# A change to a kernel

A Trainium2 kernel in raw Bass. Each change is traced through the code before it is run; then its result is given, and at the end why.

## The inputs

From the reference program:

~~~python
kernel_name = 'mk_gnn_preln_d1_gnn_r8_1ac952'
~~~

The reference program's inputs, by name, type and shape:

~~~text
x: float32 [6250, 128]
src: int32 [206250]
dst: int32 [206250]
edge_attr_50: float32 [206250, 50]
L0_gnn_fw1: float32 [50, 128]
L0_gnn_fb1: float32 [128]
L0_gnn_fw2: float32 [128, 128]
L0_gnn_fb2: float32 [128]
L0_gnn_aw1: float32 [128, 128]
L0_gnn_ab1: float32 [128]
L0_gnn_aw2: float32 [128, 128]
L0_gnn_ab2: float32 [128]
L0_gnn_ow1: float32 [128, 128]
L0_gnn_ob1: float32 [128]
L0_gnn_ow2: float32 [128, 128]
L0_gnn_ob2: float32 [128]
~~~

## The kernel

This version passes the check below. Parts that the changes do not touch are left out, as marked.

~~~python
import numpy as np
import concourse.bass as bass
from concourse import mybir
from contextlib import ExitStack
P = 128
F = 128
NG = 50
N_NODES = 6250
N_EDGES = 206250
NODE_TILES = -(-N_NODES // P)
CH = 7
N_CHUNKS = NODE_TILES // CH
CHC = CH * P
STAT_PARTS = ((0, 3), (3, N_CHUNKS))
TPG = 4
GC = TPG * P
L = 2 * TPG
PAIR_EDGES = L * P
PAIRS = -(-N_EDGES // PAIR_EDGES)
EDGE_TILES = PAIRS * L
SLOTS = 4
PARTS = ((0, 2), (2, 4))
EARLY_PAIRS = 6
MAIN_PAIRS = PAIRS - EARLY_PAIRS
MAIN_TILES = MAIN_PAIRS * L
TURNS = MAIN_PAIRS // SLOTS
WIN = 64
AGG = N_NODES + WIN
R_WINDOWS = 14
RW = AGG // R_WINDOWS
EPS = 1e-5
assert NODE_TILES == N_CHUNKS * CH and MAIN_PAIRS == TURNS * SLOTS and AGG == R_WINDOWS * RW
LEGS, LEG_TURNS = N_CHUNKS - 2, 8
LAST = ((3, 3), (3, 4), (3, 5))
REST_OUT = NODE_TILES - LEGS * CH - sum(t for _, t in LAST)
OUTPUTS = LEGS + 1 + len(LAST)
assert EARLY_PAIRS == LEGS + 1 and 0 < REST_OUT <= CH
assert LEGS * LEG_TURNS + sum(n for n, _ in LAST) == TURNS
def last_starts():
    turn, tile = LEGS * LEG_TURNS, LEGS * CH + REST_OUT
    for turns, tiles in LAST:
        yield turn, turns, tile, tiles
# ... lines 43 to 63 stand in the diff
    f32, i32, bf16 = mybir.dt.float32, mybir.dt.int32, mybir.dt.bfloat16
    ALU, ACT, AX = mybir.AluOpType, mybir.ActivationFunctionType, mybir.AxisListType
    table = nc.dram_tensor("node_table", [NODE_TILES * P, F], f32).ap()
    x_tiles = x.rearrange("(t p) f -> p t f", p=P)
    out_tiles = out.rearrange("(t p) f -> p t f", p=P)
    table_tiles = table.rearrange("(t p) f -> p t f", p=P)
    with ExitStack() as ctx:
        def sb(name, shape, dt=f32):
            return ctx.enter_context(nc.sbuf_tensor(name, shape, dt))
        def sem(name):
            return ctx.enter_context(nc.semaphore(name))
        ident = sb("ident", [P, P])
        ones = sb("ones", [P, P])
# ... lines 77 to 83 stand in the diff
        fb2_rest = sb("fb2_rest", [P, 2, F])
        fb2_rows = sb("fb2_rows", [P, TPG, F], bf16)
        xs = sb("xs", [P, NODE_TILES, F])
        hs = sb("hs", [P, 2, CH, F])
        hT = sb("hT", [P, CHC])
        mid = sb("mid", [P, CHC])
        res = sb("res", [P, CH, F])
        stats = sb("stats", [P, NODE_TILES, 6])
# ... lines 92 to 113 stand in the diff
        same, same_last = (spare[:, EDGE_TILES + i * (EDGE_TILES // 2):EDGE_TILES + (i + 1) * (EDGE_TILES // 2)].bitcast(bf16)
                           for i in range(2))
        low, high, least, fit = (spare[:, 2 * EDGE_TILES + i * PAIRS:2 * EDGE_TILES + (i + 1) * PAIRS] for i in range(4))
        r_src = sb("r_src", [P, 1], i32)
        r_x = xg[:, 0, 0, :]
        r_all = xg[:, 1:, :, :].rearrange("p s j f -> p (s j f)")
        r_dst = r_all[:, 0:EDGE_TILES]
        r_dst_i = msg[:, 1, :, :, :].rearrange("p b j f -> p (b j f)").bitcast(i32)[:, 0:EDGE_TILES]
        r_msg_s = msg[:, 0, 0, 0, :]
# ... lines 123 to 133 stand in the diff
            sem(n) for n in ("s_pool", "s_set", "s_base", "s_rel", "s_cover", "s_left"))
        s_fb2, s_step, s_var, s_std, s_rstd = (sem(n) for n in ("s_fb2", "s_step", "s_var", "s_std", "s_rstd"))
        s_h, s_hx, s_tr, s_hT, s_l1, s_mid, s_l2, s_res = (
            sem(n) for n in ("s_h", "s_hx", "s_tr", "s_hT", "s_l1", "s_mid", "s_l2", "s_res"))
        s_tab, s_out, s_xs = sem("s_tab"), sem("s_out"), sem("s_xs")
        src_in, e_src_in = sem("src_in"), sem("e_src_in")
# ... lines 140 to 152 stand in the diff
        a_l1, a_mid, a_l2, a_res, a_out = (sem(n) for n in ("a_l1", "a_mid", "a_l2", "a_res", "a_out"))
        def edges_left(eng):
            eng.wait_ge(s_left, 1)
            return eng.value_load(n_left[0:1, 0:1], min_val=0, max_val=(EDGE_TILES + PAIRS) * P)
        block = ctx.enter_context(nc.Block())
        @block.sync
        def _(sp):
            sp.dma_start(src[:, MAIN_TILES:EDGE_TILES], src_t[:, MAIN_TILES:EDGE_TILES]).then_inc(e_src_in, 16)
# ... lines 161 to 193 stand in the diff
            pool.iota(iota[:, :], pattern=[[1, RW]], base=0, channel_multiplier=0,
                      allow_small_or_imprecise_dtypes=True).then_inc(s_pool, 1)
            pool.wait_ge(s_pool, 2)
            pool.affine_select(out=ident[:, :], in_=ident[:, :], compare_op=ALU.not_equal, fill=1.0, base=0,
                               pattern=[[-1, P]], channel_multiplier=1).then_inc(s_pool, 1)
            pool.wait_ge(s_pool, 3)
            pool.wait_ge(e_src_in, 16)
            for t in range(EARLY_PAIRS * L):
                pool.indirect_dma_start(e_x[:, t, :], None, x[:, :],
                                        bass.IndirectOffsetOnAxis(ap=src[:, MAIN_TILES + t:MAIN_TILES + t + 1], axis=0))\
                    .then_inc(e_gathered[t // L], 16)
            pool.wait_ge(src_in, 16)
            pool.wait_ge(s_cover, 3)
            pool.wait_ge(s_tab, 16 * run(N_CHUNKS - 1))
            for q in range(MAIN_PAIRS):
                for h in range(2):
                    if q >= SLOTS:
                        pool.wait_ge(msg_done, run(2 * (q - SLOTS) + h))
                    for j in range(TPG * h, TPG * h + TPG):
                        pool.indirect_dma_start(xg[:, q % SLOTS, j, :], None, table[:, :],
                                                bass.IndirectOffsetOnAxis(ap=src[:, q * L + j:q * L + j + 1], axis=0))\
                            .then_inc(gathered[q % SLOTS][h], 16)
            n = edges_left(pool)
            with pool.If(n > 0):
                with pool.Fori(0, EDGE_TILES) as t:
                    pool.wait_ge(r_in, t * 32 + 32)
                    pool.wait_ge(r_msg, t + 1)
                    pool.sem_inc(r_taken, 1)
                    pool.indirect_dma_start(r_x, None, table[:, :],
                                            bass.IndirectOffsetOnAxis(ap=r_src[:, 0:1], axis=0)).then_inc(r_gat, 16)
        @block.scalar
        def _(act):
            for name, a in (("aw1_s", aw1), ("aw2_s", aw2)):
                act.dma_start(w[name][:, :], a).then_inc(s_node_wts, 16)
            for i, b in enumerate((fb2, ab2, ob2)):
# ... lines 229 to 235 stand in the diff
            def deviations(k):
                act.wait_ge(s_var, k + 1)
                m = moments[:, 2, STAT_PARTS[k][0] * CH:STAT_PARTS[k][1] * CH]
                act.activation(m, m, ACT.Sqrt).then_inc(s_std, 1)
            def relu_ln(c, b):
                act.wait_ge(s_tr, run(c, 2))
                act.wait_ge(s_hx, run(c, 2))
                for j in range(CH):
                    t = c * CH + j
# ... lines 245 to 254 stand in the diff
            act.wait_ge(s_rstd, 1)
            relu_ln(0, 0)
            relu_ln(1, 1)
            deviations(1)
            act.wait_ge(s_cols, 48)
            act.activation(warm[:, :], cols[:, 0:1], ACT.Silu)
            act.wait_ge(s_rstd, 2)
            with act.Fori(0, N_CHUNKS // 2 - 1) as pair:
                for k in range(2):
                    silu_mid(2 * pair + k, CHC, 1)
                    relu_ln(2 * pair + (k + 2), k)
            silu_mid(N_CHUNKS - 3, CHC, 1)
            relu_ln(N_CHUNKS - 1, 0)
            silu_mid(N_CHUNKS - 2, CHC, 1)
# ... lines 269 to 281 stand in the diff
                    t = e * TPG + j
                    i = act.activation(hs[:, h, j, :], e_x[:, bass.ds(t, 1), :].rearrange("p o f -> p (o f)"),
                                       ACT.Relu, bias=e_moments[:, 3, bass.ds(t, 1)],
                                       scale=e_moments[:, 2, bass.ds(t, 1)])
                i.then_inc(s_h, 1)
# ... lines 287 to 312 stand in the diff
                    act.dma_start(out_tiles[:, bass.ds(c * CH, CH), :], res[:, :, :]).then_inc(a_out, 16)
                act.wait_ge(a_out, 16 * run(N_CHUNKS - 1))
        @block.vector
        def _(dve):
            for ahead in (s_hT, s_hx, s_res, a_res, msg_done, red_done, win_added, e_msg_done):
                dve.sem_inc(ahead, AHEAD)
            step = [0]
            def moments_of(st, m):
                def link(i):
                    step[0] += 1
                    i.then_inc(s_step, 1)
                    dve.wait_ge(s_step, step[0])
# ... lines 325 to 327 left out
                link(dve.tensor_tensor(m[:, 1, :], m[:, 1, :], m[:, 1, :], ALU.mult))
                link(dve.scalar_tensor_tensor(out=m[:, 2, :], in0=m[:, 1, :], scalar=F / 4.0, in1=m[:, 2, :],
                                              op0=ALU.mult, op1=ALU.add))
                dve.tensor_scalar(m[:, 2, :], m[:, 2, :], 1.0 / F, EPS, ALU.mult, ALU.add).then_inc(s_var, 1)
            def scales_of(m, n_std):
# ... lines 333 to 336 left out
                dve.scalar_tensor_tensor(out=m[:, 3, :], in0=m[:, 0, :], scalar=-0.5, in1=m[:, 2, :],
                                         op0=ALU.mult, op1=ALU.mult).then_inc(s_rstd, 1)
            def transposed(c):
                dve.wait_ge(s_tr, run(c))
                dve.wait_ge(s_l1, run(c, 1))
                dve.tensor_copy(hT[:, :], tr_ps[:, 0:CHC]).then_inc(s_hT, 1)
            def add_h(c, b):
                dve.wait_ge(s_h, run(c))
                xc = xs[:, bass.ds(c * CH, CH), :]
# ... lines 346 to 350 left out
            for (a, node), (b, _) in zip(CHECKPOINTS, CHECKPOINTS[1:] + [(PAIRS, 0)]):
                i = dve.memset(least[:, a:b], float(node))
            i.then_inc(s_set, 1)
            for k, (first, last) in enumerate(STAT_PARTS):
                for c in range(first, last):
# ... lines 356 to 363 left out
                part = moments[:, :, first * CH:last * CH]
                moments_of(stats[:, first * CH:last * CH, :], part)
                scales_of(part, k + 1)
            def add_bias(c):
                dve.wait_ge(s_l2, run(c))
                dve.wait_ge(s_tab, run(c, 1) * 16)
                dve.tensor_tensor(res[:, :, :], l2_ps[:, 0:CHC].rearrange("p (t f) -> p t f", f=F),
                                  rows[:, 1:2, :].to_broadcast([P, CH, F]), ALU.add).then_inc(s_res, 1)
            dve.wait_ge(s_rows, 48)
            add_h(0, 0)
            with dve.Fori(0, (N_CHUNKS - 1) // 2) as pair:
# ... lines 375 to 379 left out
            def by_row(t):
                return t.rearrange("p (q j) -> p q j", j=L)
            flat = "p q o -> p (q o)"
            d_first, d_last = by_row(dst_i)[:, :, 0:1], by_row(dst_i)[:, :, L - 1:L]
            bases = misc_ps[:, 0:PAIRS]
# ... lines 385 to 388 left out
            dve.tensor_tensor(by_row(same), by_row(dst_i), d_first.to_broadcast([P, PAIRS, L]),
                              ALU.is_equal).then_inc(s_cover, 1)
            dve.tensor_tensor(by_row(same_last), by_row(dst_i), d_last.to_broadcast([P, PAIRS, L]),
# ... lines 392 to 405 left out
            for i in range(3):
                dve.tensor_copy(fb2_rows[32 * i:32 * i + 1, :, :],
                                fb2_part[32 * i:32 * i + 1, i:i + 1, :].to_broadcast([1, TPG, F])).then_inc(s_fb2, 1)
            dve.wait_ge(s_cover, 4)
            dve.tensor_scalar(other[:, :], same, -1.0, 1.0, ALU.mult, ALU.add)
# ... lines 411 to 418 left out
            dve.reduce_sum(n_well[:, 0:1], same, AX.X).then_inc(s_cover, 1)
            dve.wait_ge(s_cover, 7)
            dve.scalar_tensor_tensor(out=fit, in0=low, scalar=0.0, in1=fit, op0=ALU.is_ge, op1=ALU.mult).then_inc(s_cover, 1)
            dve.wait_ge(s_cover, 10)
            dve.scalar_tensor_tensor(out=fit, in0=high, scalar=float(WIN), in1=fit, op0=ALU.is_lt,
                                     op1=ALU.mult).then_inc(s_cover, 1)
            dve.wait_ge(s_cover, 11)
            dve.reduce_sum(n_well[:, 1:2], fit, AX.X).then_inc(s_cover, 1)
# ... lines 427 to 429 left out
            dve.tensor_scalar(n_left[:, :], left_ps, -1.0, float((EDGE_TILES + PAIRS) * P), ALU.mult,
                              ALU.add).then_inc(s_left, 1)
            for t in range(EARLY_PAIRS * L):
                if t % L == 0:
                    dve.wait_ge(e_gathered[t // L], 16 * L)
# ... lines 435 to 437 left out
            dve.wait_ge(s_step, step[0])
            moments_of(stats[:, 0:EARLY_PAIRS * L, :], e_moments)
            scales_of(e_moments, 3)
            dve.wait_ge(s_hx, run(N_CHUNKS - 1))
            dve.wait_ge(s_pool, 3)
            dve.wait_ge(s_set, 2)
            dve.wait_ge(s_rel, 2)
            dve.wait_ge(s_tab, 16 * run(N_CHUNKS - 1))
            def one_hot_first(b, q, signal):
                dve.tensor_tensor(onehot[:, b, 0, :], iota[:, 0:WIN],
                                  ends[:, 0, bass.ds(q, 1)].to_broadcast([P, WIN]), ALU.is_equal).then_inc(signal, 1)
# ... lines 449 to 461 stand in the diff
                dve.tensor_tensor(window, window, sum_ps[b][:, 0:WIN], ALU.add).then_inc(signal, 1)
            def add_main(q, b):
# ... lines 464 to 474 stand in the diff
                        dve.tensor_tensor(msg[:, b, 0, TPG * h:TPG * h + TPG, :].rearrange("p j f -> p (j f)"), fil_ps[h],
                                          xg[:, s, TPG * h:TPG * h + TPG, :].rearrange("p j f -> p (j f)"),
# ... lines 477 to 490 stand in the diff
                    e = 2 * r + h
                    dve.wait_ge(s_tr, run(e) + N_CHUNKS)
                    dve.wait_ge(s_l1, run(mlp + h, 1))
                    dve.tensor_copy(hT[:, 0:GC], e_tr_ps).then_inc(s_hT, 1)
                    if h == 0:
                        dve.wait_ge(e_oh_zero, r + 1)
                        one_hot_last(0, r + MAIN_PAIRS, e_oh_done)
                    e_rows = e_x[:, bass.ds(r * L + h * TPG, TPG), :]
                    dve.wait_ge(s_l2, run(mlp + h))
                    dve.tensor_tensor(e_rows, e_l2_ps.rearrange("p (j f) -> p j f", f=F),
                                      rows[:, 1:2, :].to_broadcast([P, TPG, F]), ALU.add).then_inc(s_res, 1)
                    dve.wait_ge(s_res, run(mlp + h))
                    dve.wait_ge(e_fil_done, run(e))
# ... lines 504 to 512 stand in the diff
            def output(first, n, k, pairs, earlies, mlp):
                xc = xs[:, bass.ds(first, n), :]
                dve.tensor_tensor(xc, xc, rows[:, 2:3, :].to_broadcast([P, n, F]), ALU.add).then_inc(s_xs, 1)
                dve.wait_ge(s_l2, run(mlp))
                dve.wait_ge(s_out, run(k, 1) * 16)
                dve.wait_ge(s_xs, k + 1)
                dve.tensor_tensor(res[:, 0:n, :], l2_ps[:, 0:n * P].rearrange("p (t f) -> p t f", f=F), xc,
                                  ALU.add).then_inc(s_res, 1)
            main_part(dve, turn, early, output)
            n = edges_left(dve)
            with dve.If(n > 0):
                dve.wait_ge(win_added, run(MAIN_PAIRS - 1))
                dve.wait_ge(s_out, 16 * run(OUTPUTS - 1))
                dve.sem_inc(r_msg, 1)
                dve.sem_inc(r_win, 1)
# ... lines 528 to 531 left out
                with dve.Fori(0, EDGE_TILES) as t:
# ... lines 533 to 535 left out
                    dve.tensor_tensor(r_msg_s, fil_ps[0][:, 0:P], r_x, ALU.mult).then_inc(r_msg, 1)
                    for k in range(R_WINDOWS):
                        dve.wait_ge(r_win, t * R_WINDOWS + (k + 1))
                        dve.tensor_scalar(r_onehot, iota[:, :], float(k * RW), r_dst[:, bass.ds(t, 1)],
                                          ALU.add, ALU.is_equal).then_inc(r_one, 1)
                        dve.wait_ge(r_win, t * R_WINDOWS + (k + 2))
                        dve.tensor_tensor(agg[:, k * RW:(k + 1) * RW], agg[:, k * RW:(k + 1) * RW], sum_ps[0][:, 0:RW],
                                          ALU.add).then_inc(r_add, 1)
                        dve.wait_ge(r_add, t * R_WINDOWS + (k + 1))
                with dve.Fori(0, N_CHUNKS) as c:
                    dve.wait_ge(a_l2, run(c))
                    dve.wait_ge(a_out, run(c, 1) * 16)
                    dve.tensor_tensor(res[:, :, :], l2_ps[:, 0:CHC].rearrange("p (t f) -> p t f", f=F),
                                      xs[:, bass.ds(c * CH, CH), :], ALU.add).then_inc(a_res, 1)
        @block.tensor
        def _(pe):
            def transposes(to, b, n_tiles):
                for j in range(n_tiles):
                    i = pe.transpose(to[:, j * P:(j + 1) * P], hs[:, b, j, :], ident[:, :])
                i.then_inc(s_tr, 1)
            def layer1(source, n_tiles, weights, summed):
                for a in range(0, n_tiles * P, GC):
                    b = min(a + GC, n_tiles * P)
                    i = pe.matmul(l1_ps[:, a:b], weights, source(a, b), start=True, stop=True)
                i.then_inc(summed, 1)
            def layer2(to, n_tiles, weights, summed):
                for j in range(n_tiles):
                    i = pe.matmul(to[:, j * P:(j + 1) * P], mid[:, j * P:(j + 1) * P], weights, start=True, stop=True)
                i.then_inc(summed, 1)
            def node_transposes(c, b):
                pe.wait_ge(s_h, run(c))
                pe.wait_ge(s_hT, run(c, 1))
                transposes(tr_ps, b, CH)
            def node_layer1(c):
                pe.wait_ge(s_hT, run(c))
                pe.wait_ge(s_mid, run(c, 1))
                layer1(lambda a, b: hT[:, a:b], CH, w["aw1_s"][:, :], s_l1)
            def node_layer2(c):
# ... lines 574 to 582 stand in the diff
            node_transposes(0, 0)
            with pe.Fori(0, (N_CHUNKS - 1) // 2) as pair:
                for k in range(2):
                    node_layer1(2 * pair + k)
                    node_transposes(2 * pair + (k + 1), (k + 1) % 2)
                    node_layer2(2 * pair + k)
            node_layer1(N_CHUNKS - 1)
            node_layer2(N_CHUNKS - 1)
            pe.wait_ge(s_set, 1)
            pe.wait_ge(s_base, 1)
# ... lines 593 to 645 stand in the diff
                def first_layer(h):
# ... lines 647 to 661 stand in the diff
                    if h == 0:
# ... lines 663 to 669 stand in the diff
                pe.wait_ge(e_added, earlies)
                pe.wait_ge(s_mid, run(mlp, 1))
                layer1(lambda a, b: agg[:, bass.ds(first * P + a, b - a)], n, w["ow1_s"][:, :], s_l1)
                pe.wait_ge(s_mid, run(mlp))
                pe.wait_ge(s_res, run(mlp, 1))
                layer2(l2_ps, n, w["ow2_s"][:, :], s_l2)
                pe.wait_ge(s_res, run(mlp))
            main_part(pe, turn, early, output)
            n = edges_left(pe)
# ... lines 679 to 685 stand in the diff
                    pe.matmul(fil_ps[0][:, 0:P], hid[:, 0, 0:P], w["fw2_s"][:, :], start=True, stop=False)
                    pe.matmul(fil_ps[0][:, 0:P], ones_b[:, :], fb2_rows[:, 0, :], start=False, stop=True)\
                        .then_inc(r_fil, 1)
                    for k in range(R_WINDOWS):
                        pe.wait_ge(r_one, t * R_WINDOWS + (k + 1))
                        pe.matmul(sum_ps[0][:, 0:RW], r_msg_s, r_onehot, start=True, stop=True).then_inc(r_win, 1)
                pe.wait_ge(r_add, EDGE_TILES * R_WINDOWS)
                with pe.Fori(0, N_CHUNKS) as c:
                    pe.wait_ge(a_mid, run(c, 1))
                    layer1(lambda a, b: agg[:, bass.ds(c * CHC + a, b - a)], CH, w["ow1_s"][:, :], a_l1)
                    pe.wait_ge(a_mid, run(c))
                    pe.wait_ge(a_res, run(c, 1))
                    layer2(l2_ps, CH, w["ow2_s"][:, :], a_l2)
_W = ["fw1", "fb1", "fw2", "fb2", "aw1", "ab1", "aw2", "ab2", "ow1", "ob1", "ow2", "ob2"]
def kernel(x, src, dst, edge_attr_50, **weights):
    import concourse.bacc as bacc
    from concourse.bass_utils import run_bass_kernel_spmd
    pad = EDGE_TILES * P - N_EDGES
    src_p = np.concatenate([np.asarray(src), np.zeros(pad, np.asarray(src).dtype)])
    dst_p = np.concatenate([np.asarray(dst), np.full(pad, N_NODES, np.asarray(dst).dtype)])
    features = np.zeros((EDGE_TILES * P, NG), np.asarray(edge_attr_50).dtype)
    features[:N_EDGES] = np.asarray(edge_attr_50)
    xp = np.zeros((NODE_TILES * P, F), np.asarray(x).dtype)
    xp[:N_NODES] = np.asarray(x)
    arrays = {
# ... lines 711 to 717 stand in the diff
    nc = bacc.Bacc("TRN2", target_bir_lowering=False, num_devices=1)
    args = [nc.dram_tensor("in_" + n, a.shape, mybir.dt.from_np(a.dtype), kind="ExternalInput").ap()
            for n, a in arrays.items()]
    out = nc.dram_tensor("out", (NODE_TILES * P, F), mybir.dt.float32, kind="ExternalOutput").ap()
    gnn_layer(nc, *args, out)
    r = run_bass_kernel_spmd(nc, [{"in_" + n: a for n, a in arrays.items()}], core_ids=[0])
    return r.results[0]["out"][:N_NODES]
~~~

## The check

Each version is built for the chip and then run in the instruction-level simulator with its race detector on. The run must end, and the outputs must be finite and agree with the reference within bounds. A version can fail by a data race, a semaphore race, a deadlock, NaN or inf, wrong values, a read of memory that it has not written, or a refusal by the build. The simulator fills memory that was never written with NaN and refuses most reads of bytes that still belong to an earlier tile. The race detector takes semaphore waits and drains, with what follows from them, as order. Queue order serves between TensorE's matmuls and transposes, except in the row-tile case below; on another engine it does not order a compute instruction's write after an earlier compute instruction's read, whatever the distance. It also counts as data races, when nothing orders them, two engines on one PSUM bank and 32-partition quadrant, reads included; two matmuls from different row tiles of one tiling mode into one bank and quadrant; and two Pool instructions in which different Q7 cores both read or both write the same 16 partitions, the cores being counted from each operand's start partition. A wait on an engine's compute instruction covers its earlier compute instructions. Most reads of SBUF or PSUM bytes last written under another tensor's name are refused, padding included.

## Change 1, to the kernel above

~~~diff
--- before.py
+++ after.py
@@ -43,21 +43,28 @@
         turn, tile = turn + turns, tile + tiles
 CHECKPOINTS = [((c + 1) * LEG_TURNS * SLOTS, (c + 1) * CHC) for c in range(LEGS - 1)] + \
     [(turn * SLOTS, tile * P) for turn, _, tile, _ in last_starts()]
+def run_of_turns(eng, turn, first_turn, turns):
+    turn(first_turn, True, False)
+    if turns > 3:
+        with eng.Fori(1, turns - 1) as t:
+            turn(first_turn + t, False, False)
+    else:
+        for t in range(1, turns - 1):
+            turn(first_turn + t, False, False)
+    turn(first_turn + (turns - 1), False, True)
 def main_part(eng, turn, early, output):
     early(0, N_CHUNKS)
     with eng.Fori(0, LEGS) as leg:
-        with eng.Fori(0, LEG_TURNS) as t:
-            turn(leg * LEG_TURNS + t)
+        run_of_turns(eng, turn, leg * LEG_TURNS, LEG_TURNS)
         early(leg + 1, leg * 3 + (N_CHUNKS + 2))
         output(leg * CH, CH, leg, leg * (LEG_TURNS * SLOTS) + LEG_TURNS * SLOTS, leg + 2, leg * 3 + (N_CHUNKS + 4))
     mlp = N_CHUNKS + 2 + 3 * LEGS
     output(LEGS * CH, REST_OUT, LEGS, LEGS * LEG_TURNS * SLOTS, EARLY_PAIRS, mlp)
     for k, (first_turn, turns, first, tiles) in enumerate(last_starts()):
-        with eng.Fori(0, turns) as t:
-            turn(t + first_turn)
+        run_of_turns(eng, turn, first_turn, turns)
         output(first, tiles, LEGS + 1 + k, (first_turn + turns) * SLOTS, EARLY_PAIRS, mlp + 1 + k)
-AHEAD = 2
-HID_AHEAD = 2 * SLOTS
+AHEAD = 4
+HALF = 64
 def run(c, d=0):
     return c + (1 + AHEAD - d)
 def gnn_layer(nc, x, src_t, dst_t, attr_t, fw1, fb1, fw2, fb2, aw1, ab1, aw2, ab2, ow1, ob1, ow2, ob2, out):
@@ -77,7 +84,8 @@
         ones_b = sb("ones_b", [P, P], bf16)
         iota = sb("iota", [P, RW])
         w = {n: sb(n, [a.shape[0], F]) for n, a in
-             (("fw1_s", fw1), ("fw2_s", fw2), ("aw1_s", aw1), ("aw2_s", aw2), ("ow1_s", ow1), ("ow2_s", ow2))}
+             (("fw2_s", fw2), ("aw1_s", aw1), ("aw2_s", aw2), ("ow1_s", ow1), ("ow2_s", ow2))}
+        fw1_s = sb("fw1_s", [P, F])
         cols = sb("cols", [P, 3])
         rows = sb("rows", [P, 3, F])
         fb2_part = sb("fb2_part", [P, 3, F], bf16)
@@ -92,22 +100,22 @@
         moments = sb("moments", [P, 4, NODE_TILES])
         agg = sb("agg", [P, AGG])
         src = sb("src", [P, EDGE_TILES], i32)
-        other = sb("other", [P, EDGE_TILES], bf16)
+        other = sb("other", [P, EDGE_TILES])
         base_i = sb("base_i", [1, PAIRS], i32)
         ends = sb("ends", [P, 2, PAIRS])
         first_dst = sb("first_dst", [1, PAIRS])
         n_well = sb("n_well", [P, 2])
         n_all = sb("n_all", [P, 1])
         n_left = sb("n_left", [P, 1], i32)
-        attr = sb("attr", [NG, SLOTS * PAIR_EDGES])
+        attr = sb("attr", [P, SLOTS * GC])
         xg = sb("xg", [P, SLOTS, L, F])
-        hid = sb("hid", [P, 3, GC])
+        hid = sb("hid", [P, 4, GC])
         msg = sb("msg", [P, 2, 2, L, F])
-        sums = sb("sums", [P, 2, 2, F])
-        onehot = sb("onehot", [P, 2, 2, WIN])
+        sums = sb("sums", [P, SLOTS, 2, F])
+        onehot = sb("onehot", [P, SLOTS, 2, WIN])
         e_x = sb("e_x", [P, EARLY_PAIRS * L, F])
         e_moments = sb("e_moments", [P, 4, EARLY_PAIRS * L])
-        e_attr = sb("e_attr", [NG, PAIR_EDGES])
+        e_attr = sb("e_attr", [P, GC])
         warm = sb("warm", [P, 1])
         spare = msg[:, :, :, :, :].rearrange("p a b j f -> p (a b j f)")
         dst_i = spare[:, 0:EDGE_TILES].bitcast(i32)
@@ -123,11 +131,12 @@
         r_onehot = msg[:, 0, 1, :, :].rearrange("p j f -> p (j f)")[:, 0:RW]
         banks = [ctx.enter_context(nc.psum_tensor(f"banks{i}", [P, 1024], f32)) for i in range(4)]
         bank = [banks[i // 2][:, 512 * (i % 2):512 * (i % 2) + 512] for i in range(8)]
-        hid_ps, fil_ps, sum_ps = bank[0:2], bank[3:5], bank[6:8]
+        hid_ps, fil_ps, sum_ps = (bank[0:2], bank[2:4]), bank[4:6], bank[6:8]
         l1_ps, tr_ps, l2_ps, misc_ps = banks
         left_ps = sum_ps[1][:, 0:1]
-        e_hid_ps, e_fil_ps = bank[2], bank[5]
-        e_l1_ps, e_tr_ps, e_l2_ps = bank[0], bank[3], bank[4]
+        r_hid_ps = bank[0][:, 0:P]
+        e_hid_ps, e_fil_ps = bank[0:2], bank[4]
+        e_l1_ps, e_tr_ps, e_l2_ps = bank[2], bank[3], bank[5]
         s_node_wts, s_wts, s_cols, s_rows, s_dst = (sem(n) for n in ("s_node_wts", "s_wts", "s_cols", "s_rows", "s_dst"))
         s_x = [sem(f"s_x{i}") for i in range(N_CHUNKS)]
         s_pool, s_set, s_base, s_rel, s_cover, s_left = (
@@ -140,13 +149,13 @@
         attr_in = [sem("attr_in_a"), sem("attr_in_b")]
         gathered = [[sem(f"gathered{s}{h}") for h in range(2)] for s in range(SLOTS)]
         e_gathered = [sem(f"e_gathered{r}") for r in range(EARLY_PAIRS)]
-        hid_sum, hid_done, fil_done, oh_zero, oh_done, msg_done, masked, red_done, win_done, win_added = (
-            sem(n) for n in ("hid_sum", "hid_done", "fil_done", "oh_zero", "oh_done", "msg_done", "masked", "red_done",
-                             "win_done", "win_added"))
-        e_attr_in, e_hid_sum, e_hid_done, e_fil_done, e_oh_zero, e_oh_done, e_msg_done, e_masked, e_red_done, \
-            e_win_done, e_added = (
+        hid_sum, hid_done, fil_done, oh_zero, oh_done, msg_done, masked, tot_done, red_done, win_done, win_added = (
+            sem(n) for n in ("hid_sum", "hid_done", "fil_done", "oh_zero", "oh_done", "msg_done", "masked", "tot_done",
+                             "red_done", "win_done", "win_added"))
+        e_attr_in, e_hid_sum, e_hid_done, e_fil_done, e_oh_zero, e_oh_done, e_msg_done, e_masked, \
+            e_tot_done, e_red_done, e_win_done, e_added = (
                 sem(n) for n in ("e_attr_in", "e_hid_sum", "e_hid_done", "e_fil_done", "e_oh_zero", "e_oh_done",
-                                 "e_msg_done", "e_masked", "e_red_done", "e_win_done", "e_added"))
+                                 "e_msg_done", "e_masked", "e_tot_done", "e_red_done", "e_win_done", "e_added"))
         r_din, r_key, r_in, r_gat, r_l1, r_hid, r_fil, r_msg, r_one, r_win, r_add, r_taken = (
             sem(n) for n in ("r_din", "r_key", "r_in", "r_gat", "r_l1", "r_hid", "r_fil", "r_msg", "r_one", "r_win",
                              "r_add", "r_taken"))
@@ -161,33 +170,43 @@
             for c in range(N_CHUNKS):
                 sp.dma_start(xs[:, c * CH:(c + 1) * CH, :], x_tiles[:, c * CH:(c + 1) * CH, :]).then_inc(s_x[c], 16)
             sp.dma_start(dst_i, dst_t).then_inc(s_dst, 16)
-            for name, a in (("fw1_s", fw1), ("fw2_s", fw2), ("ow1_s", ow1), ("ow2_s", ow2)):
+            for name, a in (("fw2_s", fw2), ("ow1_s", ow1), ("ow2_s", ow2)):
                 sp.dma_start(w[name][:, :], a).then_inc(s_wts, 16)
+            for half in range(2):
+                sp.dma_start(fw1_s[HALF * half:HALF * half + NG, :], fw1).then_inc(s_wts, 16)
             sp.dma_start(src[:, 0:MAIN_TILES], src_t[:, 0:MAIN_TILES]).then_inc(src_in, 16)
-            sp.sem_inc(s_tab, 32)
+            sp.sem_inc(s_tab, 16 * AHEAD)
             with sp.Fori(0, N_CHUNKS) as c:
                 sp.wait_ge(s_res, run(c))
                 sp.dma_start(table_tiles[:, bass.ds(c * CH, CH), :], res[:, :, :]).then_inc(s_tab, 16)
-            def turn(n):
+            def turn(n, first, last):
                 for k, (a, b) in enumerate(PARTS):
-                    sp.wait_ge(hid_sum, n * (2 * SLOTS) + (HID_AHEAD + 2 * (b - SLOTS)))
-                    sp.dma_start(attr[:, a * PAIR_EDGES:b * PAIR_EDGES],
-                                 attr_t[:, bass.ds(n * (SLOTS * PAIR_EDGES) + a * PAIR_EDGES, (b - a) * PAIR_EDGES)])\
-                        .then_inc(attr_in[k], 16)
+                    sp.wait_ge(hid_sum, run(n * SLOTS + (b - 1), SLOTS))
+                    for half in range(2):
+                        sp.dma_start(attr[HALF * half:HALF * half + NG, a * GC:b * GC],
+                                     attr_t[half, :, bass.ds(n * (SLOTS * GC) + a * GC, (b - a) * GC)])\
+                            .then_inc(attr_in[k], 16)
             def early(r, mlp):
-                sp.wait_ge(e_hid_sum, 2 * r + 1)
-                sp.dma_start(e_attr[:, :], attr_t[:, bass.ds(r * PAIR_EDGES + MAIN_PAIRS * PAIR_EDGES, PAIR_EDGES)])\
-                    .then_inc(e_attr_in, 16)
+                sp.wait_ge(e_hid_sum, r + 1)
+                for half in range(2):
+                    sp.dma_start(e_attr[HALF * half:HALF * half + NG, :],
+                                 attr_t[half, :, bass.ds(r * GC + MAIN_PAIRS * GC, GC)]).then_inc(e_attr_in, 16)
             main_part(sp, turn, early, lambda *_: None)
             n = edges_left(sp)
             with sp.If(n > 0):
                 sp.wait_ge(r_msg, 1)
                 sp.dma_start(r_dst_i, dst_t).then_inc(r_din, 16)
-                with sp.Fori(0, EDGE_TILES) as t:
-                    sp.wait_ge(r_msg, t + 1)
-                    sp.sem_inc(r_taken, 1)
-                    sp.dma_start(r_src[:, :], src_t[:, bass.ds(t, 1)], allow_slow_non_contiguous=True).then_inc(r_in, 16)
-                    sp.dma_start(attr[:, 0:P], attr_t[:, bass.ds(t * P, P)]).then_inc(r_in, 16)
+                with sp.Fori(0, PAIRS) as q:
+                    with sp.Fori(0, 2) as half:
+                        with sp.Fori(0, TPG) as j:
+                            t = q * L + half * TPG + j
+                            sp.wait_ge(r_msg, t + 1)
+                            sp.sem_inc(r_taken, 1)
+                            sp.dma_start(r_src[:, :], src_t[:, bass.ds(t, 1)],
+                                         allow_slow_non_contiguous=True).then_inc(r_in, 16)
+                            sp.dma_start(attr[0:NG, 0:P],
+                                         attr_t[bass.ds(half, 1), :, bass.ds(q * GC + j * P, P)]
+                                         .rearrange("o n p -> n (o p)")).then_inc(r_in, 16)
         @block.gpsimd
         def _(pool):
             pool.memset(ident[:, :], 0.0).then_inc(s_pool, 1)
@@ -229,7 +248,7 @@
                 act.dma_start(rows[:, i, :], b.rearrange("(o f) -> o f", o=1).to_broadcast([P, F])).then_inc(s_rows, 16)
             for i, b in enumerate((fb1, ab1, ob1)):
                 act.dma_start(cols[:, i:i + 1], b.rearrange("(f o) -> f o", o=1)).then_inc(s_cols, 16)
-            for ahead in (s_h, s_mid, a_mid, hid_done, e_hid_done):
+            for ahead in (s_h, s_mid, a_mid, hid_done, masked, e_hid_done):
                 act.sem_inc(ahead, AHEAD)
             act.sem_inc(s_out, 16 * AHEAD)
             act.sem_inc(a_out, 16 * AHEAD)
@@ -245,10 +264,10 @@
                     i = act.activation(hs[:, b, j, :], xs[:, bass.ds(t, 1), :].rearrange("p o f -> p (o f)"), ACT.Relu,
                                        bias=moments[:, 3, bass.ds(t, 1)], scale=moments[:, 2, bass.ds(t, 1)])
                 i.then_inc(s_h, 1)
-            def silu_mid(mlp, n, bias, summed=s_l1, used=s_l2, mid_done=s_mid):
+            def silu_mid(mlp, n, bias, summed=s_l1, used=s_l2, mid_done=s_mid, source=l1_ps):
                 act.wait_ge(summed, run(mlp))
                 act.wait_ge(used, run(mlp, 1))
-                act.activation(mid[:, 0:n], l1_ps[:, 0:n], ACT.Silu, bias=cols[:, bias:bias + 1]).then_inc(mid_done, 1)
+                act.activation(mid[:, 0:n], source[:, 0:n], ACT.Silu, bias=cols[:, bias:bias + 1]).then_inc(mid_done, 1)
             act.wait_ge(s_set, 1)
             act.activation(warm[:, :], ones[:, 0:1], ACT.Sqrt)
             deviations(0)
@@ -269,13 +288,28 @@
             silu_mid(N_CHUNKS - 1, CHC, 1)
             act.wait_ge(s_var, 3)
             act.activation(e_moments[:, 2, :], e_moments[:, 2, :], ACT.Sqrt).then_inc(s_std, 1)
-            def turn(n):
+            def silu_hid(q, s):
+                for h in range(2):
+                    g = 2 * q + h
+                    act.wait_ge(hid_sum, run(q))
+                    act.wait_ge(fil_done, run(g, 4))
+                    act.activation(hid[:, 2 * (s % 2) + h, :], hid_ps[s % 2][h], ACT.Silu,
+                                   bias=cols[:, 0:1]).then_inc(hid_done, 1)
+            def mask(tiles, b, signal):
+                for j in range(L):
+                    i = act.activation(msg[:, b, 1, j, :], msg[:, b, 0, j, :], ACT.Identity,
+                                       scale=other[:, bass.ds(tiles + j, 1)])
+                i.then_inc(signal, 1)
+            def turn(n, first, last):
+                if first:
+                    silu_hid(n * SLOTS, 0)
                 for s in range(SLOTS):
-                    for h in range(2):
-                        g = n * (2 * SLOTS) + (2 * s + h)
-                        act.wait_ge(hid_sum, g + (1 + HID_AHEAD))
-                        act.wait_ge(fil_done, run(g, 2))
-                        act.activation(hid[:, h, :], hid_ps[h], ACT.Silu, bias=cols[:, 0:1]).then_inc(hid_done, 1)
+                    q = n * SLOTS + s
+                    if not (last and s == SLOTS - 1):
+                        silu_hid(q + 1, s + 1)
+                    act.wait_ge(msg_done, run(2 * q + 1))
+                    act.wait_ge(red_done, run(q, 2))
+                    mask(q * L, s % 2, masked)
             def relu_early(e, h):
                 act.wait_ge(s_tr, run(e, 1) + N_CHUNKS)
                 for j in range(TPG):
@@ -287,26 +321,27 @@
             def early(r, mlp):
                 act.wait_ge(s_rstd, 3)
                 relu_early(2 * r, 0)
+                act.wait_ge(e_hid_sum, r + 2)
                 for h in range(2):
-                    e = 2 * r + h
-                    act.wait_ge(e_hid_sum, e + 2)
-                    act.wait_ge(e_fil_done, run(e, 1))
-                    act.activation(hid[:, 2, :], e_hid_ps, ACT.Silu, bias=cols[:, 0:1]).then_inc(e_hid_done, 1)
-                    if h == 0:
-                        relu_early(2 * r + 1, 1)
-                    silu_mid(mlp + h, GC, 1)
+                    act.activation(hid[:, h, :], e_hid_ps[h], ACT.Silu, bias=cols[:, 0:1]).then_inc(e_hid_done, 1)
+                relu_early(2 * r + 1, 1)
+                for h in range(2):
+                    silu_mid(mlp + h, GC, 1, source=e_l1_ps)
+                act.wait_ge(e_msg_done, run(2 * r + 1))
+                mask(r * L + MAIN_TILES, 0, e_masked)
             def output(first, n, k, pairs, earlies, mlp):
                 silu_mid(mlp, n * P, 2)
                 act.wait_ge(s_res, run(mlp))
                 act.dma_start(out_tiles[:, bass.ds(first, n), :], res[:, 0:n, :]).then_inc(s_out, 16)
             act.wait_ge(s_hx, run(N_CHUNKS - 1))
+            act.wait_ge(s_left, 1)
             main_part(act, turn, early, output)
             act.wait_ge(s_out, 16 * run(OUTPUTS - 1))
             n = edges_left(act)
             with act.If(n > 0):
                 with act.Fori(0, EDGE_TILES) as t:
                     act.wait_ge(r_l1, t + 1)
-                    act.activation(hid[:, 0, 0:P], hid_ps[0][:, 0:P], ACT.Silu, bias=cols[:, 0:1]).then_inc(r_hid, 1)
+                    act.activation(hid[:, 0, 0:P], r_hid_ps, ACT.Silu, bias=cols[:, 0:1]).then_inc(r_hid, 1)
                 with act.Fori(0, N_CHUNKS) as c:
                     silu_mid(c, CHC, 2, a_l1, a_l2, a_mid)
                     act.wait_ge(a_res, run(c))
@@ -449,13 +484,8 @@
             def one_hot_last(b, q, signal):
                 dve.scalar_tensor_tensor(out=onehot[:, b, 1, :], in0=iota[:, 0:WIN], scalar=ends[:, 1, bass.ds(q, 1)],
                                          in1=onehot[:, b, 0, :], op0=ALU.is_equal, op1=ALU.subtract).then_inc(signal, 1)
-            def mask(b, q, signal):
-                dve.tensor_tensor(msg[:, b, 1, :, :], msg[:, b, 0, :, :],
-                                  other[:, bass.ds(q * L, L)].rearrange("p (j o) -> p j o", o=1).to_broadcast([P, L, F]),
-                                  ALU.mult).then_inc(signal, 1)
-            def row_sums(b, signal):
-                dve.reduce_sum(sums[:, b, :, :], msg[:, b, :, :, :].rearrange("p m j f -> p m f j"),
-                               AX.X).then_inc(signal, 1)
+            def row_sums(s, b, m, signal):
+                dve.reduce_sum(sums[:, s, m, :], msg[:, b, m, :, :].rearrange("p j f -> p f j"), AX.X).then_inc(signal, 1)
             def add_window(q, b, signal):
                 base = dve.value_load(base_i[0:1, bass.ds(q, 1)], min_val=0, max_val=N_NODES)
                 window = agg[:, bass.ds(base, WIN)]
@@ -464,11 +494,15 @@
                 dve.wait_ge(win_done, run(q))
                 dve.wait_ge(win_added, run(q, 1))
                 add_window(q, b, win_added)
-            def turn(n):
+            def other_sums(q, s):
+                dve.wait_ge(masked, run(q))
+                row_sums(s % SLOTS, s % 2, 1, red_done)
+            def turn(n, first, last):
                 for s in range(SLOTS):
                     q, b = n * SLOTS + s, s % 2
-                    dve.wait_ge(win_done, run(q, 2))
-                    one_hot_first(b, q, oh_zero)
+                    if not (first and s < 3):
+                        add_main(q - 3, (s - 3) % 2)
+                    one_hot_first(s, q, oh_zero)
                     for h in range(2):
                         dve.wait_ge(gathered[s][h], n * (16 * TPG) + 16 * TPG)
                         dve.wait_ge(fil_done, run(2 * q + h))
@@ -477,14 +511,15 @@
                                           ALU.mult).then_inc(msg_done, 1)
                         if h == 0:
                             dve.wait_ge(oh_zero, q + 1)
-                            one_hot_last(b, q, oh_done)
-                        elif s > 0:
-                            add_main(q - 1, 1 - b)
+                            one_hot_last(s, q, oh_done)
                     dve.wait_ge(msg_done, run(2 * q + 1))
-                    mask(b, q, masked)
-                    dve.wait_ge(masked, q + 1)
-                    row_sums(b, red_done)
-                add_main(n * SLOTS + (SLOTS - 1), 1)
+                    row_sums(s, b, 0, tot_done)
+                    if not (first and s == 0):
+                        other_sums(q - 1, s - 1)
+                if last:
+                    other_sums(q, s)
+                    for d in range(2, -1, -1):
+                        add_main(q - d, (s - d) % 2)
             def early(r, mlp):
                 one_hot_first(0, r + MAIN_PAIRS, e_oh_zero)
                 for h in range(2):
@@ -504,9 +539,9 @@
                     dve.tensor_tensor(msg[:, 0, 0, TPG * h:TPG * h + TPG, :],
                                       e_fil_ps.rearrange("p (j f) -> p j f", f=F), e_rows, ALU.mult).then_inc(e_msg_done, 1)
                 dve.wait_ge(e_msg_done, run(2 * r + 1))
-                mask(0, r + MAIN_PAIRS, e_masked)
+                row_sums(0, 0, 0, e_tot_done)
                 dve.wait_ge(e_masked, r + 1)
-                row_sums(0, e_red_done)
+                row_sums(0, 0, 1, e_red_done)
                 dve.wait_ge(e_win_done, r + 1)
                 add_window(r + MAIN_PAIRS, 0, e_added)
                 dve.wait_ge(e_added, r + 1)
@@ -574,9 +609,8 @@
                 pe.wait_ge(s_mid, run(c))
                 pe.wait_ge(s_res, run(c, 1))
                 layer2(l2_ps, CH, w["aw2_s"][:, :], s_l2)
-            for ahead in (s_tr, s_l1, s_l2, a_l1, a_l2, fil_done, win_done, e_fil_done):
+            for ahead in (s_tr, s_l1, s_l2, a_l1, a_l2, hid_sum, fil_done, win_done, e_fil_done):
                 pe.sem_inc(ahead, AHEAD)
-            pe.sem_inc(hid_sum, HID_AHEAD)
             pe.sem_inc(e_hid_sum, 1)
             pe.wait_ge(s_pool, 3)
             pe.wait_ge(s_node_wts, 32)
@@ -593,53 +627,55 @@
             pe.matmul(misc_ps[:, 0:PAIRS], ones[0:1, :], first_dst[:, :], start=True, stop=True).then_inc(s_base, 1)
             pe.wait_ge(s_res, run(N_CHUNKS - 1))
             pe.wait_ge(s_fb2, 8)
-            pe.wait_ge(s_wts, 64)
+            pe.wait_ge(s_wts, 80)
             pe.wait_ge(s_cover, 13)
             pe.matmul(left_ps, ones[:, :], n_all[:, :], start=True, stop=True).then_inc(s_cover, 1)
             pe.wait_ge(s_left, 1)
             def hidden_of(to, features, signal):
-                pe.matmul(to, w["fw1_s"][:, :], features, start=True, stop=True).then_inc(signal, 1)
+                for half in range(2):
+                    at = slice(HALF * half, HALF * half + NG)
+                    i = pe.matmul(to[half], fw1_s[at, :], features[at, :], start=True, stop=True)
+                i.then_inc(signal, 1)
             def filters_of(to, b, signal):
                 for j in range(TPG):
                     pe.matmul(to[:, j * P:(j + 1) * P], hid[:, b, j * P:(j + 1) * P], w["fw2_s"][:, :],
                               start=(j == 0), stop=False)
                 pe.matmul(to, ones_b[:, :], fb2_rows[:, :, :].rearrange("p j f -> p (j f)"), start=False,
                           stop=True).then_inc(signal, 1)
-            def window_of(b, signal):
+            def window_of(s, b, signal):
                 for m in range(2):
-                    i = pe.matmul(sum_ps[b][:, 0:WIN], sums[:, b, m, :], onehot[:, b, m, :], start=(m == 0), stop=(m == 1))
+                    i = pe.matmul(sum_ps[b][:, 0:WIN], sums[:, s, m, :], onehot[:, s, m, :], start=(m == 0), stop=(m == 1))
                 i.then_inc(signal, 1)
-            def turn(n):
-                def hidden(i):
-                    if i % TPG == 0:
-                        pe.wait_ge(attr_in[i // TPG], n * 16 + 16)
-                    pe.wait_ge(hid_done, run(n * (2 * SLOTS) + i, 2))
-                    hidden_of(hid_ps[i % 2], attr[:, i * GC:(i + 1) * GC], hid_sum)
-                def filters(i):
-                    pe.wait_ge(msg_done, run(n * (2 * SLOTS) + i, 2))
-                    pe.wait_ge(hid_done, run(n * (2 * SLOTS) + i))
-                    filters_of(fil_ps[i % 2], i % 2, fil_done)
-                def window(s):
+            def turn(n, first, last):
+                def hidden(s):
                     q = n * SLOTS + s
+                    if s % 2 == 0:
+                        pe.wait_ge(attr_in[s // 2 % 2], (n + s // SLOTS) * 32 + 32)
+                    pe.wait_ge(hid_done, run(2 * q + 1, 4))
+                    hidden_of(hid_ps[s % 2], attr[:, s % SLOTS * GC:(s % SLOTS + 1) * GC], hid_sum)
+                def window(q, s):
                     pe.wait_ge(win_added, run(q, 2))
                     pe.wait_ge(oh_done, q + 1)
                     pe.wait_ge(red_done, run(q))
-                    window_of(s % 2, win_done)
-                hidden(0)
-                for i in range(2 * SLOTS):
-                    if i + 1 < 2 * SLOTS:
-                        hidden(i + 1)
-                    filters(i)
-                    if i % 2 == 1 and i > 1:
-                        window(i // 2 - 1)
-                window(SLOTS - 1)
+                    window_of(s % SLOTS, s % 2, win_done)
+                if first:
+                    hidden(0)
+                for s in range(SLOTS):
+                    q = n * SLOTS + s
+                    if not (last and s == SLOTS - 1):
+                        hidden(s + 1)
+                    for h in range(2):
+                        pe.wait_ge(msg_done, run(2 * q + h, 2))
+                        pe.wait_ge(hid_done, run(2 * q + h))
+                        filters_of(fil_ps[h], 2 * (s % 2) + h, fil_done)
+                    if not (first and s < 2):
+                        window(q - 2, s - 2)
+                if last:
+                    window(q - 1, s - 1)
+                    window(q, s)
             def early(r, mlp):
-                def start(h):
+                def transposed(h):
                     e = 2 * r + h
-                    if h == 0:
-                        pe.wait_ge(e_attr_in, r * 16 + 16)
-                    pe.wait_ge(e_hid_done, run(e, 1))
-                    hidden_of(e_hid_ps, e_attr[:, h * GC:(h + 1) * GC], e_hid_sum)
                     pe.wait_ge(s_h, run(e) + N_CHUNKS)
                     pe.wait_ge(s_hT, run(e, 1) + N_CHUNKS)
                     transposes(e_tr_ps, h, TPG)
@@ -647,15 +683,17 @@
                     pe.wait_ge(s_hT, run(2 * r + h) + N_CHUNKS)
                     pe.wait_ge(s_mid, run(mlp + h, 1))
                     pe.matmul(e_l1_ps, w["aw1_s"][:, :], hT[:, 0:GC], start=True, stop=True).then_inc(s_l1, 1)
-                start(0)
+                pe.wait_ge(e_attr_in, r * 32 + 32)
+                hidden_of(e_hid_ps, e_attr, e_hid_sum)
+                transposed(0)
                 first_layer(0)
                 for h in range(2):
                     e = 2 * r + h
                     pe.wait_ge(e_msg_done, run(e, 1))
                     pe.wait_ge(e_hid_done, run(e))
-                    filters_of(e_fil_ps, 2, e_fil_done)
+                    filters_of(e_fil_ps, h, e_fil_done)
                     if h == 0:
-                        start(1)
+                        transposed(1)
                     pe.wait_ge(s_mid, run(mlp + h))
                     pe.wait_ge(s_res, run(mlp + h, 1))
                     layer2(e_l2_ps, TPG, w["aw2_s"][:, :], s_l2)
@@ -663,7 +701,7 @@
                         first_layer(1)
                 pe.wait_ge(e_oh_done, r + 1)
                 pe.wait_ge(e_red_done, r + 1)
-                window_of(0, e_win_done)
+                window_of(0, 0, e_win_done)
                 pe.wait_ge(e_added, r + 1)
             def output(first, n, k, pairs, earlies, mlp):
                 pe.wait_ge(win_added, pairs + AHEAD)
@@ -679,7 +717,7 @@
             with pe.If(n > 0):
                 with pe.Fori(0, EDGE_TILES) as t:
                     pe.wait_ge(r_in, t * 32 + 32)
-                    pe.matmul(hid_ps[0][:, 0:P], w["fw1_s"][:, :], attr[:, 0:P], start=True, stop=True)\
+                    pe.matmul(r_hid_ps, fw1_s[0:NG, :], attr[0:NG, 0:P], start=True, stop=True)\
                         .then_inc(r_l1, 1)
                     pe.wait_ge(r_hid, t + 1)
                     pe.wait_ge(r_msg, t + 1)
@@ -711,7 +749,7 @@
         "x": xp,
         "src": np.ascontiguousarray(src_p.reshape(PAIRS, P, L).transpose(1, 0, 2).reshape(P, EDGE_TILES)),
         "dst": np.ascontiguousarray(dst_p.reshape(PAIRS, P, L).transpose(1, 0, 2).reshape(P, EDGE_TILES)),
-        "attr": np.ascontiguousarray(features.reshape(PAIRS, P, L, NG).transpose(3, 0, 2, 1).reshape(NG, EDGE_TILES * P)),
+        "attr": np.ascontiguousarray(features.reshape(PAIRS, P, 2, TPG, NG).transpose(2, 4, 0, 3, 1).reshape(2, NG, PAIRS * GC)),
     }
     for n in _W:
         arrays[n] = np.ascontiguousarray(np.asarray(weights["L0_gnn_" + n]))
~~~

### Trace

1. Hunks, in order.
 - `run_of_turns` peels each run into first, middle and last turns. `AHEAD` goes from 2 to 4, `HID_AHEAD` goes, `HALF = 64` comes.
 - `fw1_s` becomes [128, F], with rows 0-49 and 64-113 used.
 - `other` becomes f32. `attr`, `e_attr`, `hid`, `sums` and `onehot` are resized.
 - PSUM: `hid_ps` takes banks 0-3 as two pairs, `fil_ps` 4-5, `sum_ps` 6-7. In the early part `e_hid_ps` is 0-1, `e_l1` 2, `e_tr` 3, `e_fil` 4, `e_l2` 5.
 - Semaphores `tot_done` and `e_tot_done` are new. `masked` and `hid_sum` now start at AHEAD.
 - SP sends features in two halves. ACT takes the mask and runs `silu_hid` one pair ahead. DVE splits the row sums and adds windows three pairs late. PE runs hidden one pair ahead and windows two behind.
 - The fallback's reads and the host layout of `attr` follow.

2. Sizes per partition: `attr` -8192, `e_attr` -2048, `hid` +2048, `sums` +2048, `onehot` +1024, `other` +3232. The sum is -1888 bytes, so space does not grow.

3. Constants. NODE_TILES 49, N_CHUNKS 7, PAIRS 202, MAIN_PAIRS 196, TURNS 49, LEGS 5. A leg runs turn 0, `Fori(1, 7)`, turn 7. A last run of 3 takes 0, 1, 2 in Python. All 49 turns run once.

4. Host layout. `reshape(PAIRS, P, 2, TPG, NG).transpose(2, 4, 0, 3, 1)` puts edge (q, p, h*4+j) in half h, column q*512+j*128+p. Hidden column block j of bank `to[h]` therefore belongs to tile h*4+j, which `xg[:, s, TPG*h...]` also holds. The fallback index `q * GC + j * P` with `half` agrees. Its unit-dim merge is an ordinary view.

5. AHEAD. Does every `run` semaphore start at 4? `s_tab` gets `16 * AHEAD`; `masked` is in the ACT list, `hid_sum` in the PE list; `msg_done`, `red_done` and `win_added` are in DVE's. `e_hid_sum` starts at 1, is waited as r+1 by SP and r+2 by ACT, and gains one per pair. `tot_done` has no waiter, which is harmless.

6. Feature DMAs. SP waits `run(n * SLOTS + (b - 1), SLOTS)` = 4n+b. For n=0 that is 2 and 4, met by the seed. For n=1, b=2 it is 6, meaning pairs 0 and 1 are done. Each part adds 32 to `attr_in[k]`, and PE waits `(n + s // SLOTS) * 32 + 32`; the prefetch at s=4 waits part 0 of turn n+1. The next pair of DMAs starts only after the matmuls that passed that wait, so a partial count cannot pass. `e_attr_in` is alike, with r*32+32.

7. Row tiles. Operands at `slice(64, 114)` start at partition 64 on both sides, a legal row-tile start. Do two row tiles of one mode meet in a bank? Half 0 writes banks 0 and 2, half 1 writes 1 and 3, the early pair 0 and 1: never. `then_inc` sits on the second matmul only; the Trainium skill's TensorE page says matmuls complete in program order, so `hid_sum` covers both. `s_wts` is 3+2 DMAs, 80. Partitions 50-63 are never read.

8. Hidden buffers. `hidden` waits `run(2q+1, 4)`, both reads of pair q-2 from the same two banks. `silu_hid` waits `run(g, 4)` on `fil_done`, the last reader of that `hid` slot. Filters wait `hid_done` of their own group and `msg_done` of the previous pair's group. Slots 2*(s%2)+h match on both engines.

9. Deadlock, first trips. PE: hidden 0, 1, filters 0, hidden 2, filters 1, hidden 3, filters 2, window 0. ACT: silu 0, silu 1, mask 0, silu 2, mask 1. DVE: msg 0, tot 0, msg 1, tot 1, red 0, msg 2, tot 2, red 1, add 0, msg 3. Window 0 needs red 0, which needs mask 0 and msg 1, hence filters 1, already issued. Silu 2 sits behind mask 0, which needs only msg 0. Add 0 needs window 0, issued before filters 3.
 A middle pair shifts this. In the last turn DVE does red q, then adds q-2, q-1, q; PE's window q waits add q-2, already reachable. No cycle appears.

10. `msg`. DVE overwrites `msg[:, b, 0]` for q+2. ACT's read is closed by `dve.wait_ge(masked, run(q))` in pair q+1. DVE's own `row_sums` read is not ordered by its queue; the chain is PE's wait on `msg_done` of pair q+1, covering the earlier reduction, then DVE's wait on `fil_done`. ACT overwrites `msg[:, b, 1]` after `red_done` run(q, 2). In the first two pairs of a run the previous run has drained.

11. `sums` and `onehot`, four slots. At pair q DVE runs `add_main(q - 3)`, waiting `win_done` of q-3, which covers window q-4, the last reader of slot s. A first turn skips this for s<3, but the preceding `if last` block waited for every window. The one-hot's own earlier read by `one_hot_last` is covered through `oh_done` and that window. Negative indices work: -1%4=3, -1%2=1.

12. `sum_ps`. Window q waits `win_added` run(q, 2), so DVE's read of that bank has ended. Parity agrees, since 4n is even.

13. Early part, PSUM. On entering from a run, PE passed `red_done` of the last pair, so DVE has left banks 4-5; ACT left 0-3 because the filters waited `hid_done`. On first entry PE passed `s_res`, `s_hT`, `s_mid` and `s_left`. Inside, bank 2 is rewritten after `s_mid`, bank 3 after `s_hT`, bank 4 after `e_msg_done`, bank 5 after `s_res`.

14. Early part, removed wait: ACT no longer waits `e_fil_done` before writing `hid[:, h]`. Could PE still be reading slots 0-1 for an earlier pair? `act.wait_ge(e_hid_sum, r + 2)` covers all earlier PE work, that reading included. After it, `silu_hid` waits `hid_sum` of a matmul behind the early filters.

15. Early mask. ACT waits `e_msg_done` run(2r+1); DVE waits `e_masked` r+1 before the second sum. ACT does relu(1) and both `silu_mid` first, and these depend on transposes and layer 1 that PE issues without needing the mask. No loop.

16. `other` is written before `s_left`, which ACT waits before `main_part`. The `Identity` scale is an f32 [128,1] operand, as the skill permits. The setup views in `msg` are overwritten by ACT only after `e_msg_done`, which follows DVE's setup reads.

17. Output. `layer1` fills banks 0-1 and `layer2` banks 4-5 after `win_added`, which covers all DVE reads of the run; PE leaves after `s_res`. The next hidden writes then find banks 0-1 read, through `s_mid`. Some DVE lines are left out, and nothing printed makes them depend on the old constants.

18. Weighing. No fault was found. The riskiest new access is ACT's read of `msg[:, b, 0]` against DVE's rewrite two pairs later, closed by `dve.wait_ge(masked, run(q))` in `other_sums`. Next is the row-tiled pair of matmuls, closed by separate banks. The forecast is a pass, with remaining doubt in long transitive chains and the builder's handling of dynamic views.

Verdict before the run: it passes the check (chance of passing: 82 in 100).

### Result

The version passed the check. It also gave the right result on a Trainium2 chip.

## Why change 1 passed

A near version deadlocked:

~~~text
DeadlockException: Deadlock detected!
simulate(): machine quiescent with 34 timeline(s) still parked — deadlock:
  Core 0: SP waits for DVE, DVE waits for SP.
  The program has branches, so an instruction said to be still to come may never run.
  Core 0: SP is stuck at I-12022 (FusedRegOps, just before kernel.py:181): s_res (Sem130) is 4 and must be >= 5. DVE I-8035 (TensorTensor, kernel.py:405) would add 1, but DVE is stuck at it; 11 more instructions would add to it.
  Core 0: DVE is stuck at I-8035 (TensorTensor, kernel.py:405): s_tab
~~~

From that version to this one:

~~~diff
--- before.py
+++ after.py
@@ -176,5 +176,5 @@
                 sp.dma_start(fw1_s[HALF * half:HALF * half + NG, :], fw1).then_inc(s_wts, 16)
             sp.dma_start(src[:, 0:MAIN_TILES], src_t[:, 0:MAIN_TILES]).then_inc(src_in, 16)
-            sp.sem_inc(s_tab, 32)
+            sp.sem_inc(s_tab, 16 * AHEAD)
             with sp.Fori(0, N_CHUNKS) as c:
                 sp.wait_ge(s_res, run(c))
~~~

The place most easily broken is the seed of `s_tab` once `AHEAD` goes from 2 to 4. In `add_bias`, DVE waits `run(c, 1) * 16`, which for c=0 is (0 + 1 + 4 - 1) * 16 = 64. SP issues no table DMA before `sp.wait_ge(s_res, run(c))`, which asks for 5, and DVE adds to `s_res` beyond its seed of 4 only after its own wait. The seed must therefore supply all 64, and `sp.sem_inc(s_tab, 16 * AHEAD)` does.

The near version kept `sp.sem_inc(s_tab, 32)`, exact for the old `AHEAD = 2`. Its message shows the circle: SP holds at `s_res` 4, needing 5, and DVE I-8035, which would add the missing 1, is itself stuck on `s_tab`. The message is cut off there; that 32 faces 64 follows from the code. The later wait `16 * run(N_CHUNKS - 1)` is 176, which is 64 plus seven DMAs of 16.

The rule comes from the code: a wait offset by `AHEAD` needs a seed scaled by the same `AHEAD`. The other counters that are waited on through `run` are seeded from the constant, and the new `masked` and `hid_sum` entries join those lists. The reordered pipeline holds too, with `dve.wait_ge(masked, run(q))` guarding ACT's read of `msg`.

The trace in hindsight. The forecast was right. Step 5 decided the point the near run exposes: it asked whether every `run` semaphore starts at 4 and found `16 * AHEAD` on `s_tab`. It did not compute the first wait, 64, nor the circle through `s_res`, and step 18 ranked ACT's read of `msg` as the riskiest place instead. The space sum of -1888 bytes, the feature waits 2, 4 and 6, the bank map and the trip order of step 9 all recount correctly.

Step 17 rested partly on left-out DVE lines. The pass settles, for the simulator, the doubts about long wait chains and dynamic views; the chip run adds a right result.

To carry over. When a look-ahead constant inside a wait helper is raised, recompute the first-trip wait of each semaphore that uses it against its initial increment, DMA-scaled ones included, and check for literals that matched only the old value.
